# A change to a kernel

A Trainium2 kernel in raw Bass. Each change is traced through the code before it is run; then its result is given, and at the end why.

## The inputs

From the reference program:

~~~python
kernel_name = 'mk_xattn_ffn_d1_seqx_r2_d97cf2'
~~~

The reference program's inputs, by name, type and shape:

~~~text
x: float32 [8, 1024, 512]
ctx_1024: float32 [8, 2048, 512]
mask_BxS2_bf1: bool [8, 2048]
L0_xattn_Wq: float32 [512, 512]
L0_xattn_Wk: float32 [512, 512]
L0_xattn_Wv: float32 [512, 512]
L0_xattn_Wo: float32 [512, 512]
L0_xattn_bo: float32 [512]
L0_xattn_g1: float32 [512]
L0_xattn_b1: float32 [512]
L0_xattn_g2: float32 [512]
L0_xattn_b2: float32 [512]
L0_ffn_weight: float32 [512, 512]
L0_ffn_bias: float32 [512]
~~~

## The kernel

This version passes the check below. Parts that the changes do not touch are left out, as marked.

~~~python
from contextlib import ExitStack
import concourse.bass as bass
from concourse import mybir
F32, F16, F8, U8 = mybir.dt.float32, mybir.dt.float16, mybir.dt.float8e4, mybir.dt.uint8
ALU, ACT, AX = mybir.AluOpType, mybir.ActivationFunctionType, mybir.AxisListType
P = 128
def ds(start, n):
    return slice(start, start + n)
HALF = 512
EPS = 1e-5
MASK_K = MASK_Q = 60000.0
MAX_SCALE = 256.0
W_SCALE = 64.0
BLOCK = 32
# ... lines 15 to 18 left out
class Chain:
    def __init__(self, eng, sem, mark):
        self.eng, self.sem, self.mark, self.n = eng, sem, mark, 0
    def did(self, ins):
        ins.then_inc(self.sem, 1)
        self.n += 1
# ... lines 25 to 29 left out
def build(nc, x, ctx_in, mask, wqT, wkT, wvT, woT, bo, affine_in, w, wb, out):
    B, T, D = x.shape
    C = ctx_in.shape[1]
    H, HD = 16, D // 16
    CC = D // P
    G = H * HD // P
    J = P // HD
    assert (T, C, D, CC, G, J) == (1024, 2048, 512, 4, 4, 4)
    KT = C // P
    NU = 2 * G
    QT = HALF // P
    XCH, CCH = T // HALF, C // HALF
    NCH = XCH + CCH
    qk = lambda f: [("qk", f, i) for i in range(4)]
    vs = lambda f: [("v", f, i) for i in range(4)]
    FRONT = [p for f in range(NCH) for p in qk(f) + (vs(f) if XCH <= f < NCH - 2 else [])] + vs(NCH - 2) + vs(NCH - 1)
# ... lines 46 to 52 left out
    DURING = dict(zip(FRONT[-16:], [3, 3, 3, 3] + [3, 3, 3, 3] + [0, 3, 3, 3] + [4, 4, 4, 3]))
    TURN_AFTER = FRONT[-2]
    CALLS_FIRST = XCH
    NEXT_AT = (2, T // P - 1)
    CALLS = CCH + T // P + len(NEXT_AT)
    def call_x1(b, i):
# ... lines 59 to 64 stand in the diff
    TT = T // P
    split_dram = nc.dram_tensor("weights_split", [P, 3 * CC * D], F32, kind="Internal").ap()
    wd_dram = nc.dram_tensor("ffn_weights_quantised", [P, CC * D], F32, kind="Internal").ap()
    wo_dram = nc.dram_tensor("out_weights_split", [P, CC * D], F32, kind="Internal").ap()
    levels = nc.dram_tensor("levels", [2, HALF], F16, kind="Internal").ap()
    mask_dram = nc.dram_tensor("mask_rows", [B, C], F16, kind="Internal").ap()
    nc.disable_value_cache = True
    with ExitStack() as es:
        sb = lambda name, shape, dt: es.enter_context(nc.sbuf_tensor(name, shape, dt))
        sem = lambda name: es.enter_context(nc.semaphore(name))
        KA = sb("keys_stacked", [P, H * C], F16)
        QA = sb("queries_stacked", [P, NU * J * HALF], F16)
        V = sb("values", [P, KT * D], F32)
        WO, WD = (sb(f"w{n}T", [P, CC, D], F32) for n in "od")
        W3 = sb("wkT_wvT_wqT", [P, 3 * CC * D], F32)
        split = lambda t: t.bitcast(F16).rearrange("p (s c d) -> p s c d", s=2, c=CC)
        WK, WV, WQ = (split(W3[:, CC * D * i:CC * D * i + CC * D]) for i in range(3))
        R = sb("region", [P, 8192], F32)
        T4 = [split(R[:, 2048 * i:2048 * i + 2048]) for i in range(2)]
        XB = [t.rearrange("p (n d) -> p n d", n=4) for t in (R[:, 4096:6144], V[:, 12 * D:16 * D], V[:, 8 * D:12 * D])]
        chunk_tokens = lambda c: XB[(0, 1, 2, 0, 1, 0)[c]]
        PR = [R[:, 2048 * i:2048 * i + 2048] for i in range(4)]
        SUMS = [W3[:, J * HALF * i:J * HALF * (i + 1)] for i in range(3)] + \
            [sb("sums3", [P, J * HALF], F32)[:, :]] + [w_[:, :, :].rearrange("p c d -> p (c d)") for w_ in (WD, WO)]
        KS = [t.bitcast(F16).rearrange("p (s g t) -> p s g t", s=2, g=G) for t in (R[:, 6144:8192], SUMS[3])]
        AO = QA[:, :].bitcast(F32)
        AO_UNIT = J * HALF // 2
# ... lines 92 to 98 stand in the diff
        RL = sb("row_sums_inverse", [P, HALF], F32)
        TF = [RL[:, :], sb("tokens_full", [P, HALF], F32)[:, :]]
        TF_FIRST = [V[:, D * i:D * i + D] for i in (6, 7)]
        Y8 = [RL[:, P * i:P * i + P].bitcast(F8) for i in range(2)]
        bo_all, wb_all = V[:, 4 * D:5 * D], V[:, 5 * D:6 * D]
        ident = sb("ident", [P, P], F32)
        ones = sb("ones", [P, HD], F32)
        zeros = sb("zeros", [HD, P], F16)
        spare = sb("spare", [P, 4], F32)
        affine = sb("affine", [P, 4, CC], F32)
# ... lines 109 to 120 left out
        mT = [sb(f"max_rows{i}", [J * QT, P], F16) for i in range(2)]
        amax, qscale, inv64 = (sb(n, [P, NB], F32) for n in ("amax", "qscale", "inv64"))
        scale64 = [sb(f"scale64_{i}", [P, NB], F32) for i in range(2)]
        PS = es.enter_context(nc.psum_tensor("banks", [P, 8, HALF], F32))
        MXB = [PS[:, 0:2, :], PS[:, 2:4, :]]
        bank = lambda c: PS[:, c, :]
        OB, LB = bank(6), bank(7)
        PJB = [OB, LB]
        LEAD = 4
        out_bank = lambda i: bank((0, 1, 6, 7)[i % LEAD])
        turn_bank = lambda n: PS[0:J * QT, 7 if n == NU - 1 else 4, 0:P]
        def wide(n, tile):
            return n == NU - 1 or n == NU - 2 and tile >= 9
        def score_bank(n, tile, j):
            if wide(n, tile):
                slot = 4 * (KT * (n - NU + 2) + tile - 9) + j
                return bank((4, 5, 0, 1, 2, 3)[slot % 6]), 2 if slot < 2 else 6 if slot >= 6 else None
            if n == 0 and tile < 8:
                slot = 4 * tile + j + 1
                return bank((7, 4, 5)[slot % 3]), 3 if slot > 3 else None
            if tile < 4:
                return bank((7, 4, 5)[(4 * tile + j) % 3]), 3
            if tile < 8 or n == NU - 2:
                return bank(4 + j % 2), 3 if tile == 4 and j < 2 else 2
            slot = 4 * (tile - 8) + j + ((tile, j) >= (10, 2))
            return bank((7, 4, 5)[slot % 3]), 2 if tile == 10 and j >= 2 else 3
# ... lines 147 to 153 stand in the diff
        s_fs = sem("ffn_weights_stored")
        s_fl = sem("ffn_weights_loaded")
        s_tf = sem("full_tokens_copied")
        s_tl = sem("tokens_low_part")
        s_wr = sem("projection_weights_loaded")
        s_id = sem("ident_steps")
        s_cst = sem("constants_set")
        s_msk = sem("mask_steps")
        s_mdr = sem("mask_rows_stored")
# ... lines 163 to 189 left out
        s_wof = sem("full_out_weights_loaded")
        s_woh = sem("out_weights_high_part")
        s_wol = sem("out_weights_low_part")
        s_wos = sem("out_weights_stored")
# ... lines 194 to 208 left out
        s_xd = sem("quantised")
        s_rn = sem("x1_rstd_made")
        s_tt = sem("quantised_transposed")
        s_tc = sem("quantised_copied")
# ... lines 213 to 215 left out
        s_dve = sem("vector_chain")
        s_aparts = [sem(f"mark{i}") for i in range(3)]
        blk = es.enter_context(nc.Block())
        @blk.sync
        def _(e):
# ... lines 221 to 260 stand in the diff
                    e.wait_ge(s_tp, b * (CC * NCH) + CC * (turned + 1))
                    tokens(c, context_chunks(b)[:, c - XCH])
                def stack(c):
                    parts = (0, 0, 1) if c >= XCH else (0, 1, 0)
                    for h in range(2):
                        gs = slice(2 * h, 2 * h + 2)
                        e.wait_ge(s_k2, (b * NCH + c) * G + 2 * h + 2)
                        for i, part in enumerate(parts):
                            for j in range(J):
                                rows = ds(PARTS[j % 2][i], HD)
                                k0 = (c - XCH) * HALF
                                dst = KAv[rows, gs, j, k0:k0 + HALF] if c >= XCH else QAv[rows, gs, c, j, :]
                                e.dma_start(dst, KS[c % 2][HD * j:HD * j + HD, part, gs, :]).then_inc(s_kd[c % 2][h], 16)
                KAv = KA[:, :].rearrange("p (g j t) -> p g j t", g=G, j=J)
                QAv = QA[:, :].rearrange("p (g q j t) -> p g q j t", g=G, q=2, j=J)
                context_tokens(3, 0)
                for par in range(2):
# ... lines 278 to 285 stand in the diff
                                levels[1:2].rearrange("a (o t) -> a o t", o=1)
                                .broadcast_to([1, NU * J // 2, HALF])).then_inc(s_mk, 16)
                for c in range(NCH):
                    if c == 0:
                        context_tokens(4, 1)
# ... lines 291 to 296 stand in the diff
                            e.wait_ge(s_pv, (b * NU + NU - 2) * KT + 4 + 5)
                            e.dma_start(WOS, wo_dram).then_inc(s_wo, 16)
                        e.wait_ge(s_mc, b * NU + 2 * g + q + 1)
                        for par in range(2):
                            for a in range(2):
                                row = QA[MASK[par] + 1:MASK[par] + 2, ds(((2 * g + q) * J + 2 * a + par) * HALF, HALF)]
                                e.dma_start(row.rearrange("o (r p) -> o r p", p=P),
                                            mT[q][ds(8 * par + QT * a, QT), :]).then_inc(s_mr, 16)
                e.wait_ge(s_pv, b * (NU * KT) + (NU - 1) * KT + 6 + 4)
                for row, src in ((bo_all, bo), (wb_all, wb)):
                    e.dma_start(row, src.rearrange("(a n) -> a n", a=1).broadcast_to([P, D])).then_inc(s_xl[0], 16)
                e.wait_ge(s_pv, b * (NU * KT) + (NU - 1) * KT + 14 + 4)
                e.wait_ge(s_pr, 14 * (b * NU + NU) + 2)
                for h, (first, n) in enumerate(RESIDUAL):
                    e.dma_start(X1[:, ds(first, n), :], xb[:, first // 4, ds(first % 4, n), :]).then_inc(s_xl[h], 16)
                e.dma_start(SUMS[4], wd_dram).then_inc(s_fl, 16)
                e.wait_ge(s_pv, b * (NU * KT) + NU * KT + 4)
                if b + 1 < B:
                    for c in range(2):
                        tokens(c, x_chunks(b + 1)[:, c])
                    projection_weights()
                    tokens(XCH, context_chunks(b + 1)[:, 0])
                ob = out[ds(b, 1)].rearrange("a (i p) d -> p (a i) d", p=P)
# ... lines 320 to 322 left out
            e.wait_ge(s_out[0], B * 64)
            e.wait_ge(s_out[1], B * 64 + 16)
            for c in range(3):
                e.wait_ge(s_x[c], B * NCH // 3 * 16)
            e.wait_ge(s_wr, B * 16)
        @blk.gpsimd
        def _(e):
# ... lines 330 to 335 left out
            e.memset(zeros[:, P // 2:P], 0.0).then_inc(s_mxd, 2)
            for i, (s, n) in enumerate(((s_oc, 1), (s_on, 1), (s_an, 1), (s_out[1], 16))):
                e.memset(spare[:, i:i + 1], 0.0).then_inc(s, n)
            e.memset(mhalf[:, :], -0.5).then_inc(s_pr, 2)
            e.wait_ge(s_pr, 2)
# ... lines 341 to 357 stand in the diff
                    e.wait_ge(s_nx, (b + 1) * NCH + c)
                    e.tensor_tensor(rs[:, :], ve[:, :], mhalf[:, :], ALU.pow).then_inc(s_nr, 1)
                    e.wait_ge(s_nr, 2 * (b * XCH + c) + 1)
                    e.tensor_tensor(nb[:, :], mv[:, :, 0], rs[:, :], ALU.mult).then_inc(s_nr, 1)
                    e.wait_ge(s_nr, 2 * (b * XCH + c) + 2)
                    e.tensor_scalar(nb[:, :], nb[:, :], -1.0, None, ALU.mult).then_inc(s_rs, 1)
                def low_tokens(b, c, full, call=None, halfway=None):
                    for cc in range(CC):
                        e.wait_ge(s_te, b * (CC * NCH) + (CC * c + cc + 1))
                        e.tensor_tensor(T4[c % 2][:, 1, cc, :], full[cc % 2], T4[c % 2][:, 0, cc, :],
                                        ALU.subtract).then_inc(s_tl, 1)
# ... lines 369 to 374 left out
                for c in range(1, NCH):
                    low_tokens(b, c, TF, b * CALLS + (CALLS_FIRST + c + 2 - XCH) if c + 1 < NCH else None)
                for g in range(0, G):
                    for q in range(2):
                        n = b * NU + 2 * g + q
                        def pair(p, dst, halfway=None):
                            i = 2 * (p % 2)
                            for h in range(2):
                                half = ds(2 * HALF * h, 2 * HALF)
                                e.wait_ge(s_ex, n * (KT * J) + (2 * p + 1) * J + 2 * h + 4)
                                e.tensor_tensor(SUMS[dst][:, half], PR[i][:, half], PR[i + 1][:, half],
                                                ALU.add).then_inc(s_pr, 1)
# ... lines 387 to 391 left out
                        def merge(i, p, src):
# ... lines 393 to 395 left out
                            e.dma_start(SUMS[first], SUMS[src], accum_op=ALU.add).then_inc(s_acc, 16)
                        def merge_late(p, src):
                            e.wait_ge(s_pr, n * 14 + 2 + 2 * (p + 1))
                            e.dma_start(SUMS[second], SUMS[src], accum_op=ALU.add).then_inc(s_ac2, 16)
                        def merge_last():
                            e.wait_ge(s_ac2, (late - 1) * 16)
                            src = buffers(2 * g + q - 1)[2]
                            e.wait_ge(s_pr, n * 14 + 2)
                            e.dma_start(SUMS[second], SUMS[src], accum_op=ALU.add).then_inc(s_ac2, 16)
# ... lines 405 to 416 left out
                        def normalise():
                            e.wait_ge(s_inv, n - 1)
                            ao = AO[:, ds((2 * g + q - 2) * AO_UNIT, HALF)]
                            e.tensor_tensor(ao, ao, RL[:, :], ALU.mult).then_inc(s_an, 1)
                        e.wait_ge(s_pv, n * KT + 4 + (3 if g + q == 0 else 4))
                        pair(2, two, normalise if 2 * g + q >= 2 else None)
                        if g + q > 0:
                            e.wait_ge(s_ac2, late * 16)
                        pair(3, three)
# ... lines 426 to 432 stand in the diff
                        e.wait_ge(s_acc, (3 * n + 1) * 16)
                        pair(5, one)
                        merge(2, 3, three)
                        merge_late(5, one)
                        pair(6, two)
                        if 2 * g + q < NU - 2:
# ... lines 439 to 442 left out
                            for h in range(2):
                                half = ds(2 * HALF * h, 2 * HALF)
                                e.wait_ge(s_ex, n * (KT * J) + 15 * J + 2 * h + 4)
                                e.tensor_tensor(SUMS[5][:, half], PR[2][:, half], PR[3][:, half],
                                                ALU.add).then_inc(s_pt, 1)
                def out_bias(i):
                    for h, (first, n) in enumerate(RESIDUAL):
                        if i == first:
                            e.wait_ge(s_xl[h], b * 48 + 48 if h == 0 else b * 16 + 16)
                    e.tensor_tensor(X1[:, i, :], X1[:, i, :], bo_all, ALU.add).then_inc(s_xb, 1)
                def x1_rstd(i):
# ... lines 454 to 459 left out
                    e.tensor_scalar(shift[:, :], mv1[i % 2][:, 0:1], out[:, :], -1.0,
                                    ALU.mult, ALU.mult).then_inc(s_rs, 1)
                def full_size(i):
                    e.wait_ge(s_qd, b * TT + i + 1)
                    e.tensor_tensor(XD[i % 2].rearrange("p (k e) -> p k e", e=BLOCK),
                                    Y8[i % 2].rearrange("p (k e) -> p k e", e=BLOCK),
                                    scale64[i % 2][:, :].rearrange("p (k o) -> p k o", o=1)
                                    .broadcast_to([P, NB, BLOCK]), ALU.mult).then_inc(s_xd, 1)
                out_bias(0)
                out_bias(1)
                for i in range(TT + 1):
                    if i < TT:
                        x1_rstd(i)
                    if i > 0:
                        full_size(i - 1)
                        e.tensor_tensor(X1[:, i - 1, :], X1[:, i - 1, :], wb_all, ALU.add).then_inc(s_fb, 1)
                    if i + 2 < TT:
                        out_bias(i + 2)
                    if i == NEXT_AT[0] and b + 1 < B:
                        next_rstd(0)
                if b + 1 < B:
                    low_tokens(b + 1, 0, TF_FIRST, halfway=lambda: next_rstd(1))
        @blk.vector
        def _(e):
            ch = Chain(e, s_dve, s_aparts[2])
            sums_turned = TF[1].rearrange("p (k e) -> p k e", e=HD)
            def norm_stats(tiles, stats, mean_var, var, twice=False):
                for i, t in enumerate(tiles):
                    ch.did(e.bn_stats(stats[:, i, :], t))
                    if i == 1:
                        yield
                ch.settle_apart()
                for i in range(len(tiles)):
                    ch.did(e.bn_aggr(mean_var[:, i, :], stats[:, i, :]))
                ch.settle()
                if twice:
                    e.tensor_scalar(var, mean_var[:, :, 1], 1 + EPS, EPS * EPS, ALU.mult, ALU.add).then_inc(s_ve, 1)
                else:
                    e.tensor_scalar(var, mean_var[:, :, 1], EPS, None, ALU.add).then_inc(s_ve, 1)
            def centre(dst, src, mean, rstd):
                return e.tensor_scalar(dst, src, mean, rstd, ALU.subtract, ALU.mult)
            def token_stats(c, b, call):
                e.wait_ge(s_x[c % 3], b * (NCH // 3 * 16) + c // 3 * 16 + 16)
                if c >= XCH:
                    e.wait_ge(s_rs, call - 1)
                yield from norm_stats([chunk_tokens(c)[:, i, :] for i in range(4)], stats, mv, ve[:, :], c < XCH)
            def norm(c, b, call):
                tiles = [chunk_tokens(c)[:, i, :] for i in range(4)]
                twice = c < XCH
# ... lines 509 to 516 left out
            def fp6_small(t, y8, scale):
                tb = t.rearrange("p (k e) -> p k e", e=BLOCK)
                yb = y8.rearrange("p (k e) -> p k e", e=BLOCK)
                ch.did(e.tensor_reduce(amax[:, :], tb, AX.X, ALU.max, apply_absolute_value=True))
                ch.settle()
                ch.did(e.tensor_scalar(qscale[:, :], amax[:, :], 1.0 / FP6_MAX, SCALE_MIN, ALU.mult, ALU.max))
                ch.settle()
                ch.did(e.reciprocal(inv64[:, :], qscale[:, :]))
                ch.did(e.tensor_scalar(scale[:, :], qscale[:, :], FP8_STEP, None, ALU.mult))
                ch.settle()
                ch.did(e.tensor_scalar(inv64[:, :], inv64[:, :], 1.0 / FP8_STEP, None, ALU.mult))
                ch.settle_apart()
# ... lines 529 to 554 stand in the diff
                yield from norm(1, b, calls[1])
            for _ in queries_tokens(0, (1, 2)):
                pass
            for b in range(B):
                def low_part(f, i):
                    j = FRONT.index(("qk", f, i))
                    e.wait_ge(s_k1, b * (NCH * G) + G * f + i + 1)
                    e.scalar_tensor_tensor(KS[f % 2][:, 1, i, :], PJB[j % 2], 1.0 / W_SCALE, KS[f % 2][:, 0, i, :],
                                           ALU.mult, ALU.subtract).then_inc(s_k2, 1)
# ... lines 564 to 574 left out
                def unit(g, q, last):
# ... lines 576 to 578 left out
                    def invert_first(m):
                        e.wait_ge(s_on, m + 2)
                        ch.did(e.transpose(TF[1], RL[:, :]))
                        ch.settle()
                        ch.did(e.reciprocal(sums_turned[:, :, 0], sums_turned[:, :, 0]))
                    def invert_rest():
                        ch.settle()
                        e.transpose(RL[:, :].rearrange("p (k e) -> p k e", e=HD),
                                    sums_turned[:, :, 0:1].broadcast_to([P, HALF // HD, HD])).then_inc(s_inv, 1)
                    def normalise(m, n):
                        e.wait_ge(s_inv, m + 1)
                        ao = AO[:, ds(n * AO_UNIT, HALF)]
                        e.tensor_tensor(ao, ao, RL[:, :], ALU.mult).then_inc(s_an, 1)
                    def last_sums(m):
# ... lines 593 to 596 left out
                        def pair(p, dst):
                            i = 2 * (p % 2)
                            for h in range(2):
                                half = ds(2 * HALF * h, 2 * HALF)
                                made(2 * p + 1, h)
                                e.tensor_tensor(SUMS[dst][:, half], PR[i][:, half], PR[i + 1][:, half],
                                                ALU.add).then_inc(s_pr, 1)
                        def add(t, last_of_pair):
                            for h in range(2):
                                half = ds(2 * HALF * h, 2 * HALF)
                                made(t, h)
                                ins = e.tensor_tensor(SUMS[one][:, half], SUMS[one][:, half], PR[t % 4][:, half],
                                                      ALU.add)
                                if last_of_pair:
                                    ins.then_inc(s_pr, 1)
                                else:
                                    ch.did(ins)
                        def parts(u):
                            e.wait_ge(s_an, b * NU + u + 2)
                            ao = AO[:, ds(u * AO_UNIT, HALF)]
                            ch.did(e.tensor_copy(ao_part(u, 0), ao))
                            ch.settle()
                            e.tensor_tensor(ao_part(u, 1), ao, ao_part(u, 0), ALU.subtract).then_inc(s_al, 1)
# ... lines 620 to 639 left out
                        for p in (5, 6):
                            e.wait_ge(s_pr, m * 14 + 2 + 2 * p)
                            add(2 * p, False)
                            ch.settle()
                            add(2 * p + 1, True)
# ... lines 645 to 670 left out
                for j, (p, f, i) in enumerate(FRONT):
                    if j > 0 and FRONT[j - 1][0] == "qk":
                        low_part(*FRONT[j - 1][1:])
                    if p == "qk" and i == 0:
                        parts = iter(())
                        if f + 2 < NCH:
# ... lines 677 to 682 stand in the diff
                        done += 1
                        if done == NHEAD + 16:
                            maxima(0, 0, NHEAD + 16)
                for t in range(QT):
                    max_row(2 * NHEAD + 2 * t, 1, t)
# ... lines 688 to 692 left out
                parts = [token_stats(c, b + 1, call_next(b, NEXT_AT[c])) if b + 1 < B else iter(()) for c in range(XCH)]
                def x1_sum(i):
                    e.wait_ge(s_op, b * TT + i + 1)
                    e.wait_ge(s_xb, b * TT + i + 1)
                    e.scalar_tensor_tensor(X1[:, i, :], out_bank(i), 1.0 / W_SCALE, X1[:, i, :],
                                           ALU.mult, ALU.add).then_inc(s_x1, 1)
                def x1_stats(i):
                    e.wait_ge(s_x1, b * TT + i + 1)
                    ch.did(e.bn_stats(stats1[:, 0, :], X1[:, i, :]))
                def x1_variance(i):
# ... lines 703 to 705 left out
                    ch.settle()
                    ch.did(e.bn_aggr(mv1[i % 2][:, :], stats1[:, 0, :]))
                    ch.settle()
                    e.tensor_scalar(ve1[i % 2][:, :], mv1[i % 2][:, 1:2], EPS, None, ALU.add).then_inc(s_ve, 1)
                blocks = lambda t: t.rearrange("p (k e) -> p k e", e=BLOCK)
                def block_maxima(i):
                    e.wait_ge(s_nz, b * TT + i + 1)
                    ch.did(e.tensor_reduce(amax[:, :], blocks(XD[i % 2]), AX.X, ALU.max, apply_absolute_value=True))
                def block_scales(i):
                    if i >= 2:
                        e.wait_ge(s_xd, 4 + b * TT + i - 1)
                    ch.settle()
                    ch.did(e.tensor_scalar(scale64[i % 2][:, :], amax[:, :], FP8_STEP / FP6_MAX, FP8_STEP * SCALE_MIN,
                                           ALU.mult, ALU.max))
                def block_inverses(i):
                    ch.settle()
                    ch.did(e.reciprocal(inv64[:, :], scale64[i % 2][:, :]))
                def quantise(i):
                    ch.settle()
                    e.tensor_tensor(blocks(Y8[i % 2]), blocks(XD[i % 2]),
                                    inv64[:, :].rearrange("p (k o) -> p k o", o=1).broadcast_to([P, NB, BLOCK]),
                                    ALU.mult, saturate=False).then_inc(s_qd, 1)
                def y_tile(i):
                    e.wait_ge(s_ff, b * TT + i + 1)
                    e.wait_ge(s_fb, b * TT + i + 1)
                    e.tensor_tensor(X1[:, i, :], bank(4 + i % 2), X1[:, i, :], ALU.add).then_inc(s_y, 1)
                def last_part():
# ... lines 733 to 735 left out
                    e.tensor_tensor(ao_part(NU - 1, 1), AO[:, ds((NU - 1) * AO_UNIT, HALF)], ao_part(NU - 1, 0),
                                    ALU.subtract).then_inc(s_ll, 1)
                for i in range(TT + 3):
# ... lines 739 to 755 left out
                        for _ in parts[1]:
                            pass
                    if i >= 3:
                        y_tile(i - 3)
                    if 1 <= i <= NEXT_AT[0]:
# ... lines 761 to 780 stand in the diff
                        k = CC * c + cc
                        e.wait_ge(s_tp, b * (CC * NCH) + k + 1)
                        if k >= 2:
                            e.wait_ge(s_tl, b * (CC * NCH) + k - 1)
                        for dst, done in ((full[cc % 2], s_tf), (T4[buf][:, 0, cc, :], s_te)):
                            e.activation(dst, bank(first_bank + cc % 2), ACT.Identity,
                                         bias=affine[:, 2 * x_side + 1, cc:cc + 1],
                                         scale=affine[:, 2 * x_side, cc:cc + 1]).then_inc(done, 1)
                def centred(c, first, n):
                    e.wait_ge(s_rs, call_next(b, NEXT_AT[c]))
                    for i in range(first, first + n):
                        ins = e.activation(chunk_tokens(c)[:, i, :], chunk_tokens(c)[:, i, :], ACT.Identity,
                                           bias=nb[:, i:i + 1], scale=rs[:, i:i + 1])
                    if first + n == 4:
                        ins.then_inc(s_nx, 1)
                def high_part(f, i, j):
                    if f > 1 and i % 2 == 0:
                        e.wait_ge(s_kd[f % 2][i // 2], (b * NCH // 2 + f // 2) * (16 * 3 * J))
                    e.wait_ge(s_pj, b * len(FRONT) + j + 1)
                    e.activation(KS[f % 2][:, 0, i, :], PJB[j % 2], ACT.Copy, scale=1.0 / W_SCALE).then_inc(s_k1, 1)
                def value(f, i, j):
                    e.wait_ge(s_pj, b * len(FRONT) + j + 1)
                    e.activation(V[:, ds((4 * (f - XCH) + i) * D, D)], PJB[j % 2], ACT.Copy,
                                 scale=1.0 / W_SCALE).then_inc(s_vv, 1)
                def exps(m, k, u, halfway=None):
# ... lines 806 to 808 left out
                    for j in range(J):
# ... lines 810 to 816 left out
                        e.activation(PR[u % 4][:, j * HALF:j * HALF + HALF], score_bank(m % NU, kt, j)[0], ACT.Exp,
                                     scale=SCALE).then_inc(s_ex, 1)
                        if j == 1 and halfway:
                            halfway()
                def turned_maxima(n, buf):
                    e.wait_ge(s_mt, b * NU + n + 1)
                    e.activation(mT[buf][:, :], turn_bank(n), ACT.Copy, scale=1.0 / MAX_SCALE).then_inc(s_mc, 1)
                def unit(g, q, last):
# ... lines 825 to 828 left out
                    def row_sums(m, steps):
                        e.wait_ge(s_an, m + 1)
                        e.wait_ge(s_pv, m * KT + 4 + steps)
                        e.activation(RL[:, :], LB, ACT.Copy).then_inc(s_on, 1)
# ... lines 833 to 848 left out
                    def outputs():
# ... lines 850 to 853 left out
                        e.activation(AO[:, ds(n * AO_UNIT, HALF)], OB, ACT.Copy).then_inc(s_oc, 1)
                    if not end:
                        exps(m + 1, 0, 0, outputs)
                    else:
                        outputs()
                        row_sums(m, KT)
                        e.wait_ge(s_an, m + 2)
                        e.activation(ao_part(n, 0), AO[:, ds(n * AO_UNIT, HALF)], ACT.Copy).then_inc(s_lh, 1)
# ... lines 862 to 867 stand in the diff
                            if f == 0 and i + 1 == TURN_AT:
                                e.wait_ge(s_out[1], b * 64 + 16)
                            turned(b, f + 1, (f + 1) % 2, int(f + 1 < XCH), range(CC // 2 * (i + 1 - TURN_AT), CC // 2 * (i + 2 - TURN_AT)))
                    else:
                        value(f, i, j)
# ... lines 873 to 880 left out
                for i in range(TT + 2):
                    if i >= 2:
                        k = i - 2
                        e.wait_ge(s_tt, 4 + b * TT + k + 1)
                        if k >= 2:
                            e.wait_ge(s_ff, b * TT + k - 1)
                        e.activation(XDT[k % 2], bank(2 + k % 2).rearrange("p (c t) -> p c t", c=CC),
                                     ACT.Copy).then_inc(s_tc, 1)
                    if i < TT:
                        e.wait_ge(s_rs, call_x1(b, i))
                        e.activation(XD[i % 2], X1[:, i, :], ACT.Identity, bias=nb1[i % 2][:, :],
                                     scale=rs1[i % 2][:, :]).then_inc(s_nz, 1)
                    if i in (4, 5) and b + 1 < B:
# ... lines 894 to 896 left out
                    if i >= TT and b + 1 < B:
                        turned(b + 1, 0, 0, 1, range(2 * (i - TT), 2 * (i - TT) + 2), TF_FIRST, 6)
                if b + 1 < B:
                    centred(1, 0, 4)
                apart(e, s_aparts[1])
        @blk.tensor
        def _(e):
            def turn(dst, src):
                for i in range(4):
# ... lines 906 to 918 stand in the diff
                    if c == 1 and b > 0:
                        e.wait_ge(s_y, b * TT)
                    for cc in range(CC):
                        k = CC * c + cc
                        if k >= 2:
                            e.wait_ge(s_te, b * (CC * NCH) + k - 1)
                        turn(bank(first_bank + cc % 2), lambda i: chunk_tokens(c)[:, i, cc * P:cc * P + P]).then_inc(s_tp, 1)
                        yield
                def contract(bank, lhs, rhs):
                    for cc in range(CC):
                        mm = e.matmul(bank, lhs(cc), rhs(cc), start=(cc == 0), stop=(cc == CC - 1))
                    return mm
                def contract_split(bank, lhs, rhs, beside, turning):
                    for cc in range(CC):
                        for i, (p, r) in enumerate(((0, 0), (0, 1), (1, 0))):
                            mm = e.matmul(bank, lhs(p, cc), rhs(r, cc), start=(cc == 0 and i == 0),
                                          stop=(cc == CC - 1 and i == 2))
                        next(beside, None)
                        if cc % 2 == 0:
                            next(turning, None)
                    return mm
                def front():
# ... lines 941 to 947 stand in the diff
                            if d in (0, NHEAD):
                                c = XCH + CCH // 2 if d == 0 else NCH
                                for parity in range(2):
                                    e.wait_ge(s_kd[parity][0], (b * NCH // 2 + c // 2) * (16 * 3 * J))
                            if d == 0:
                                e.wait_ge(s_mk, 16 * H + b * 64 + 64)
                            r, u = HEAD[d % NHEAD]
                            e.wait_ge(s_mxd, b * NH + (d + 1))
# ... lines 956 to 961 stand in the diff
                            p2, f2, i2 = FRONT[j - 2]
                            if p2 == "qk":
                                e.wait_ge(s_k2, b * (NCH * G) + G * f2 + i2 + 1)
                            else:
                                e.wait_ge(s_vv, b * KT + 4 * (f2 - XCH) + i2 + 1)
                        tok = T4[f % 2]
                        if p == "qk" and i == TURN_AT and f + 1 < NCH:
                            turns = turn_chunk(b, f + 1)
                        turning = turns if p == "qk" and i - TURN_AT in (0, 1) and f + 1 < NCH else iter(())
                        beside = head(done, DURING.get((p, f, i), 0))
                        done += DURING.get((p, f, i), 0)
                        if p == "qk":
                            W = WK if f >= XCH else WQ
# ... lines 975 to 983 left out
                def max_pair(parity, g, q, r, h, loaded=False):
                    a, t, c = piece(r, h)
                    for i in range(2):
                        rows = ds(2 * HD * i, HD + 1)
                        dst = MXB[parity][:, i, :]
                        queries = QA[rows, ds(((2 * g + q) * J + 2 * a + i) * HALF + t * P, P)]
                        keys = KA[rows, ds((g * J + 2 * a + i) * C + c * HALF, HALF)]
# ... lines 991 to 1129 left out
                for parity in range(2):
                    e.wait_ge(s_kd[parity][1], (b + 1) * NCH // 2 * (16 * 3 * J))
# ... lines 1132 to 1154 left out
                def turn_quantised(k):
                    e.wait_ge(s_xd, 4 + b * TT + k + 1)
                    if k >= 2:
                        e.wait_ge(s_tc, 4 + b * TT + k - 1)
                    turn(bank(2 + k % 2), lambda c: XD[k % 2][:, c * P:c * P + P]).then_inc(s_tt, 1)
                def ffn(k):
                    e.wait_ge(s_tc, 4 + b * TT + k + 1)
# ... lines 1162 to 1165 left out
                    contract(bank(4 + k % 2), lambda cc: XDT[k % 2][:, cc, :],
                             lambda cc: WD[:, cc, :]).then_inc(s_ff, 1)
# ... lines 1168 to 1208 left out
~~~

## The check

Each version is built for the chip and then run in the instruction-level simulator with its race detector on. The run must end, and the outputs must be finite and agree with the reference within bounds. A version can fail by a data race, a semaphore race, a deadlock, NaN or inf, wrong values, a read of memory that it has not written, or a refusal by the build. The simulator fills memory that was never written with NaN and refuses most reads of bytes that still belong to an earlier tile. The race detector takes semaphore waits and drains, with what follows from them, as order. Queue order serves between TensorE's matmuls and transposes, except in the row-tile case below; on another engine it does not order a compute instruction's write after an earlier compute instruction's read, whatever the distance. It also counts as data races, when nothing orders them, two engines on one PSUM bank and 32-partition quadrant, reads included; two matmuls from different row tiles of one tiling mode into one bank and quadrant; and two Pool instructions in which different Q7 cores both read or both write the same 16 partitions, the cores being counted from each operand's start partition. A wait on an engine's compute instruction covers its earlier compute instructions. Most reads of SBUF or PSUM bytes last written under another tensor's name are refused, padding included.

## Change 1, to the kernel above

~~~diff
--- before.py
+++ after.py
@@ -59,6 +59,7 @@
         return b * CALLS + CALLS_FIRST + CCH + i + 1 + (sum(a < i for a in NEXT_AT) if b + 1 < B else 0)
     call_next = lambda b, i: call_x1(b, i) + 1
     TURN_AT = 1
+    WO_SPLIT_AT = ("qk", 5, 0)
     NB = D // BLOCK
     RESIDUAL = ((0, 1), (1, 1), (2, 2), (4, 4))
     SCALE = float(HD) ** -0.5
@@ -92,7 +93,14 @@
         ao_part = lambda n, part: QA[:, ds(n * 2 * AO_UNIT + AO_UNIT + part * HALF, HALF)]
         WOS = WO[:, :, :].rearrange("p c d -> p (c d)")
         WOP = split(WOS)
-        WO_FIRST = split(AO[:, 2 * AO_UNIT:4 * AO_UNIT])
+        WO_FIRST = split(WD[:, :, :].rearrange("p c d -> p (c d)"))
+        KAF = KA[:, :].bitcast(F32)
+        SPLIT = KAF[:, 0:3 * CC * D]
+        SPLIT_ORDER = (2, 0, 1)
+        MASK_U8 = KAF[0:B, 4 * CC * D:4 * CC * D + C // 4].bitcast(U8)
+        MASK_ROWS = KAF[0:B, 5 * CC * D:5 * CC * D + C // 2].bitcast(F16)
+        W_FULL = WO[:, :, :]
+        W_SMALL = WD[:, CC - 1, D - P:D].bitcast(F8)
         X1 = R[:, 0:4096].rearrange("p (i d) -> p i d", i=TT)
         XD = [V[:, D * i:D * i + D] for i in range(2)]
         XDT = [V[:, D * (2 + i):D * (3 + i)].rearrange("p (c t) -> p c t", c=CC) for i in range(2)]
@@ -147,7 +155,9 @@
         def buffers(n):
             return [(0, 1, 2, 3, 4), (3, 1, 0, 2, 4), (2, 1, 3, 0, 4)][n % 3]
         s_w = sem("weights_loaded")
-        s_wf = sem("full_projection_weights_loaded")
+        s_wf = [sem(f"full_projection_weights_loaded{i}") for i in range(3)]
+        s_wq = sem("query_weights_split_and_copied")
+        s_ww = sem("ffn_weights_full_loaded")
         s_wh = sem("weights_high_part")
         s_wl = sem("weights_low_part")
         s_wd = sem("split_weights_stored")
@@ -221,40 +231,40 @@
             x_chunks = lambda b: x[ds(b, 1)].rearrange("a (c n p) d -> p (a c) n d", p=P, n=4)
             def tokens(c, src):
                 e.dma_start(chunk_tokens(c), src).then_inc(s_x[c % 3], 16)
-            for i, src in enumerate((wkT, wvT, wqT)):
+            context_chunks = lambda b: ctx_in[ds(b, 1)].rearrange("a (c n p) d -> p (a c) n d", p=P, n=4)
+            def projection_weights():
+                e.dma_start(W3[:, :], split_dram).then_inc(s_wr, 16)
+            for i in SPLIT_ORDER:
                 e.dma_start(W3[:, CC * D * i:CC * D * i + CC * D].rearrange("p (c d) -> p c d", c=CC),
-                            src.rearrange("(c p) n -> p c n", p=P)).then_inc(s_wf, 16)
-            e.dma_start(XB[0], w.rearrange("(n p) c -> p n c", p=P)).then_inc(s_w, 16)
-            e.dma_start(R[0:B, 0:C // 4].bitcast(U8), mask).then_inc(s_w, 16)
+                            (wkT, wvT, wqT)[i].rearrange("(c p) n -> p c n", p=P)).then_inc(s_wf[i], 16)
+                if i == SPLIT_ORDER[0]:
+                    tokens(0, x_chunks(0)[:, 0])
             e.dma_start(affine[:, :, :], affine_in).then_inc(s_w, 16)
+            e.dma_start(MASK_U8, mask).then_inc(s_w, 16)
             tokens(1, x_chunks(0)[:, 1])
-            e.dma_start(WO[:, :, :], woT.rearrange("(c p) n -> p c n", p=P)).then_inc(s_wof, 16)
+            e.wait_ge(s_wl, 1)
+            q_cols = ds(2 * CC * D, CC * D)
+            e.dma_start(W3[:, q_cols], SPLIT[:, q_cols]).then_inc(s_wq, 16)
+            tokens(XCH, context_chunks(0)[:, 0])
             e.wait_ge(s_wl, 3)
-            e.dma_start(split_dram, V[:, 0:3 * CC * D]).then_inc(s_wd, 16)
-            e.wait_ge(s_tt, 4)
-            tokens(0, x_chunks(0)[:, 0])
-            e.wait_ge(s_tc, 4)
-            e.dma_start(wd_dram, SUMS[4]).then_inc(s_fs, 16)
-            e.wait_ge(s_msk, 2)
-            e.dma_start(mask_dram, R[0:B, 1024:1024 + C // 2].bitcast(F16)).then_inc(s_mdr, 16)
+            e.dma_start(W3[:, 0:2 * CC * D], SPLIT[:, 0:2 * CC * D]).then_inc(s_wr, 16)
+            e.dma_start(split_dram, SPLIT).then_inc(s_wd, 16)
+            e.dma_start(W_FULL, w.rearrange("(n p) c -> p n c", p=P)).then_inc(s_ww, 16)
+            e.wait_ge(s_msk, 1)
+            e.dma_start(mask_dram, MASK_ROWS).then_inc(s_mdr, 16)
             e.wait_ge(s_cst, 2)
             e.dma_start(levels.rearrange("(a r) c -> a r c", a=1),
                         QA[0:1, 0:2 * HALF].rearrange("a (r c) -> a r c", r=2)).then_inc(s_mdr, 16)
             e.wait_ge(s_mdr, 32)
+            e.wait_ge(s_wq, 16)
+            e.wait_ge(s_wr, 16)
+            e.wait_ge(s_wd, 16)
             for par in range(2):
                 for a in range(H // 2):
                     e.dma_start(KA[MASK[par] + 1:MASK[par] + 2, ds((2 * a + par) * C, C)]
                                 .rearrange("p (o t) -> p o t", t=HALF),
                                 levels[0:1].rearrange("a (o t) -> a o t", o=1)
                                 .broadcast_to([1, C // HALF, HALF])).then_inc(s_mk, 16)
-            def projection_weights():
-                e.dma_start(W3[:, :], split_dram).then_inc(s_wr, 16)
-            context_chunks = lambda b: ctx_in[ds(b, 1)].rearrange("a (c n p) d -> p (a c) n d", p=P, n=4)
-            e.wait_ge(s_wol, 1)
-            e.dma_start(wo_dram, AO[:, 2 * AO_UNIT:4 * AO_UNIT]).then_inc(s_wos, 16)
-            e.wait_ge(s_wd, 16)
-            projection_weights()
-            tokens(XCH, context_chunks(0)[:, 0])
             for b in range(0, B):
                 xb = x_chunks(b)
                 def context_tokens(c, turned):
@@ -278,8 +288,6 @@
                     e.dma_start(KA[MASK[par]:MASK[par] + 1, :].rearrange("p (a j t) -> p a j t", j=2, t=C)[:, :, par],
                                 mask_dram[ds(b, 1), :].rearrange("b (o t) -> b o t", o=1)
                                 .broadcast_to([1, H // 2, C])).then_inc(s_mk, 16)
-                if b == 0:
-                    e.wait_ge(s_wos, 16)
                 for par in range(2):
                     e.dma_start(QA[MASK[par]:MASK[par] + 1, :]
                                 .rearrange("p (a j t) -> p a j t", j=2, t=HALF)[:, :, par],
@@ -291,6 +299,14 @@
                     if c == 2:
                         context_tokens(5, 3)
                     stack(c)
+                    if b == 0 and c == 3:
+                        e.wait_ge(s_tt, 4)
+                        e.wait_ge(s_tc, 4)
+                        e.dma_start(wd_dram, SUMS[4]).then_inc(s_fs, 16)
+                        e.dma_start(WO[:, :, :], woT.rearrange("(c p) n -> p c n", p=P)).then_inc(s_wof, 16)
+                    if b == 0 and c == NCH - 1:
+                        e.wait_ge(s_wol, 1)
+                        e.dma_start(wo_dram, SUMS[4]).then_inc(s_wos, 16)
                 for g in range(0, NU // 2):
                     for q in range(2):
                         if 2 * g + q == NU - 1:
@@ -341,17 +357,11 @@
             e.memset(QA[0:1, 0:HALF], MAX_SCALE).then_inc(s_cst, 1)
             e.memset(QA[0:1, HALF:2 * HALF], MASK_Q).then_inc(s_cst, 1)
             e.wait_ge(s_cst, 2)
-            e.wait_ge(s_w, 16 * 3)
-            e.tensor_copy(R[0:B, 2048:2048 + C], R[0:B, 0:C // 4].bitcast(U8)).then_inc(s_msk, 1)
-            e.wait_ge(s_msk, 1)
-            e.tensor_scalar(R[0:B, 1024:1024 + C // 2].bitcast(F16), R[0:B, 2048:2048 + C], MASK_K, -MASK_K,
-                            ALU.mult, ALU.add).then_inc(s_msk, 1)
             def rstd(count, var=ve, out=rs):
                 e.wait_ge(s_ve, count)
                 e.tensor_tensor(out[:, :], var[:, :], mhalf[:, 0:var.shape[1]], ALU.pow).then_inc(s_rs, 1)
             for c in range(CALLS_FIRST):
                 rstd(c + 1)
-            e.wait_ge(s_mdr, 32)
             for b in range(0, B):
                 def next_rstd(c):
                     e.wait_ge(s_ve, call_next(b, NEXT_AT[c]))
@@ -426,7 +436,7 @@
                         merge(1, 2, two)
                         e.wait_ge(s_pv, n * KT + 4 + 6)
                         if g + q == 0:
-                            e.wait_ge(s_fs, 16)
+                            e.wait_ge(s_wos, 16)
                             if b > 0:
                                 e.wait_ge(s_ff, b * TT)
                         pair(4, second)
@@ -529,26 +539,21 @@
                 return e.tensor_tensor(yb, tb, inv64[:, :].rearrange("p (k o) -> p k o", o=1)
                                        .broadcast_to([P, NB, BLOCK]), ALU.mult, saturate=False)
             def fp6(t):
-                ch.did(fp6_small(t, Y8[0], scale64[0]))
+                ch.did(fp6_small(t, W_SMALL, scale64[0]))
                 ch.settle_apart()
-                tb, yb = (v.rearrange("p (k e) -> p k e", e=BLOCK) for v in (t, Y8[0]))
+                tb, yb = (v.rearrange("p (k e) -> p k e", e=BLOCK) for v in (t, W_SMALL))
                 return e.tensor_tensor(tb, yb, scale64[0][:, :].rearrange("p (k o) -> p k o", o=1)
                                        .broadcast_to([P, NB, BLOCK]), ALU.mult)
-            e.wait_ge(s_wf, 48)
-            for i in range(3):
-                e.wait_ge(s_wh, i + 1)
-                vi = split(V[:, CC * D * i:CC * D * (i + 1)])
-                e.scalar_tensor_tensor(vi[:, 1, :, :].rearrange("p c d -> p (c d)"), W3[:, CC * D * i:CC * D * (i + 1)],
-                                       W_SCALE, vi[:, 0, :, :].rearrange("p c d -> p (c d)"),
+            e.wait_ge(s_w, 16 * 2)
+            e.tensor_scalar(MASK_ROWS, MASK_U8, MASK_K, -MASK_K, ALU.mult, ALU.add).then_inc(s_msk, 1)
+            for n, i in enumerate(SPLIT_ORDER):
+                e.wait_ge(s_wf[i], 16)
+                e.wait_ge(s_wh, n + 1)
+                part = split(SPLIT[:, CC * D * i:CC * D * (i + 1)])
+                e.scalar_tensor_tensor(part[:, 1, :, :].rearrange("p c d -> p (c d)"),
+                                       W3[:, CC * D * i:CC * D * (i + 1)], W_SCALE,
+                                       part[:, 0, :, :].rearrange("p c d -> p (c d)"),
                                        ALU.mult, ALU.subtract).then_inc(s_wl, 1)
-            e.wait_ge(s_w, 16 * 3)
-            for n in range(4):
-                fp6(XB[0][:, n, :]).then_inc(s_xd, 1)
-            e.wait_ge(s_wof, 16)
-            e.wait_ge(s_woh, 1)
-            e.scalar_tensor_tensor(WO_FIRST[:, 1, :, :].rearrange("p c d -> p (c d)"), WOS, W_SCALE,
-                                   WO_FIRST[:, 0, :, :].rearrange("p c d -> p (c d)"),
-                                   ALU.mult, ALU.subtract).then_inc(s_wol, 1)
             def queries_tokens(b, calls):
                 yield from norm(0, b, calls[0])
                 yield
@@ -677,6 +682,15 @@
                             parts = norm(f + 2, b, b * CALLS + (CALLS_FIRST + f + 3 - XCH))
                     if p == "qk":
                         next(parts, None)
+                    if b == 0 and (p, f) == ("v", 2):
+                        if i == 0:
+                            e.wait_ge(s_ww, 16)
+                        fp6(W_FULL[:, i, :]).then_inc(s_xd, 1)
+                    if b == 0 and (p, f, i) == WO_SPLIT_AT:
+                        e.wait_ge(s_woh, 1)
+                        e.scalar_tensor_tensor(WO_FIRST[:, 1, :, :].rearrange("p c d -> p (c d)"), WOS, W_SCALE,
+                                               WO_FIRST[:, 0, :, :].rearrange("p c d -> p (c d)"),
+                                               ALU.mult, ALU.subtract).then_inc(s_wol, 1)
                     for _ in range(DURING.get((p, f, i), 0)):
                         r, u = HEAD[done % NHEAD]
                         reduce_half(done, done % 2, u, r, done // NHEAD)
@@ -761,20 +775,12 @@
                         next(parts[0], None)
         @blk.scalar
         def _(e):
-            e.wait_ge(s_wf, 48)
-            for i in range(3):
-                vi = split(V[:, CC * D * i:CC * D * (i + 1)])
-                e.activation(vi[:, 0, :, :].rearrange("p c d -> p (c d)"), W3[:, CC * D * i:CC * D * (i + 1)],
+            for i in SPLIT_ORDER:
+                e.wait_ge(s_wf[i], 16)
+                part = split(SPLIT[:, CC * D * i:CC * D * (i + 1)])
+                e.activation(part[:, 0, :, :].rearrange("p c d -> p (c d)"), W3[:, CC * D * i:CC * D * (i + 1)],
                              ACT.Copy, scale=W_SCALE).then_inc(s_wh, 1)
-            for n in range(4):
-                e.wait_ge(s_tt, n + 1)
-                e.activation(WD[:, :, n * P:n * P + P], PS[:, n % 2, :].rearrange("p (c t) -> p c t", c=CC),
-                             ACT.Copy).then_inc(s_tc, 1)
-            e.wait_ge(s_wof, 16)
-            e.wait_ge(s_cst, 2)
-            e.activation(WO_FIRST[:, 0, :, :].rearrange("p c d -> p (c d)"), WOS, ACT.Copy,
-                         scale=W_SCALE).then_inc(s_woh, 1)
-            e.wait_ge(s_mdr, 32)
+            e.wait_ge(s_w, 16 * 2)
             for b in range(0, B):
                 def turned(b, c, buf, x_side, ccs=range(CC), full=TF, first_bank=4):
                     for cc in ccs:
@@ -862,6 +868,15 @@
                 if b == 0:
                     turned(0, 0, 0, 1, range(CC), TF_FIRST, 6)
                 for j, (p, f, i) in enumerate(FRONT):
+                    if b == 0 and (p, f) == ("qk", 3):
+                        e.wait_ge(s_tt, i + 1)
+                        e.activation(WD[:, :, i * P:i * P + P], PS[:, i % 2, :].rearrange("p (c t) -> p c t", c=CC),
+                                     ACT.Copy).then_inc(s_tc, 1)
+                    if b == 0 and (p, f, i) == WO_SPLIT_AT:
+                        e.wait_ge(s_wof, 16)
+                        e.wait_ge(s_fs, 16)
+                        e.activation(WO_FIRST[:, 0, :, :].rearrange("p c d -> p (c d)"), WOS, ACT.Copy,
+                                     scale=W_SCALE).then_inc(s_woh, 1)
                     if p == "qk":
                         high_part(f, i, j)
                         if 0 <= i + 1 - TURN_AT < 2 and f + 1 < NCH:
@@ -906,13 +921,6 @@
                     mm = e.transpose(dst[:, i * P:i * P + P], src(i), ident[:, :])
                 return mm
             e.wait_ge(s_id, 2)
-            for n in range(4):
-                e.wait_ge(s_xd, n + 1)
-                if n >= 2:
-                    e.wait_ge(s_tc, n - 1)
-                turn(bank(n % 2), lambda c: XB[0][:, n, c * P:c * P + P]).then_inc(s_tt, 1)
-            e.wait_ge(s_tc, 4)
-            e.wait_ge(s_w, 16 * 3)
             for b in range(0, B):
                 def turn_chunk(b, c, first_bank=4):
                     e.wait_ge(s_nx, b * NCH + c + 1)
@@ -941,7 +949,10 @@
                     if b == 0:
                         for _ in turn_chunk(0, 0, 6):
                             pass
-                    e.wait_ge(s_wr, b * 16 + 16)
+                    if b == 0:
+                        e.wait_ge(s_wq, 16)
+                    else:
+                        e.wait_ge(s_wr, b * 16 + 16)
                     done = 0
                     def head(first, n):
                         for d in range(first, first + n):
@@ -956,6 +967,15 @@
                             max_pair(d % 2, 0, u, r, d // NHEAD)
                             yield
                     for j, (p, f, i) in enumerate(FRONT):
+                        if b == 0 and (p, f, i) == ("qk", XCH, 0):
+                            e.wait_ge(s_wr, 16)
+                        if b == 0 and (p, f) == ("qk", 3):
+                            e.wait_ge(s_xd, i + 1)
+                            if i >= 2:
+                                e.wait_ge(s_tc, i - 1)
+                            turn(bank(i % 2), lambda c: W_FULL[:, i, c * P:c * P + P]).then_inc(s_tt, 1)
+                        if b == 0 and (p, f, i) == FRONT[-16]:
+                            e.wait_ge(s_tc, 4)
                         if p == "qk" and i == 0:
                             e.wait_ge(s_tl, b * (CC * NCH) + CC * (f + 1))
                         if j >= 2:
~~~

### Trace

1. The hunks, in order:
- `WO_SPLIT_AT` is added.
- `WO_FIRST` moves from AO to WD. New views of KA: `SPLIT`, `MASK_U8`, `MASK_ROWS`. `W_FULL` is WO, and `W_SMALL` is the last 128 words of WD.
- `s_wf` becomes three semaphores; `s_wq` and `s_ww` are added.
- The sync prologue is rewritten: weights, tokens, W3 refilled from SPLIT, mask store, waits before the KA rows. The `s_wos` wait before the QA mask rows goes. After stack(3) and stack(5), the `wd_dram` store, WO load and `wo_dram` store appear.
- Pool loses the mask conversion and its `s_mdr` wait; pair(4) waits `s_wos`, not `s_fs`.
- Vector does the mask, the splits into KA, fp6 at ("v",2), and the out-weight split at ("qk",5,0).
- Scalar does the splits, WD copies at ("qk",3), and the high part at ("qk",5,0).
- PE does its four turns at ("qk",3), with new waits on `s_wq`, `s_wr`, `s_tc`.

2. KA views. KA has 16*2048 F16, so KAF has 16384 words. SPLIT covers 0..6143, MASK_U8 8192..8703 (2048 bytes), MASK_ROWS 10240..11263 (2048 F16). They are disjoint and inside. W_SMALL is 128 words = 512 F8 = D. Shapes fit. All are bitcasts of KA or WD, so the written name stays the same.

3. Splits. Scalar waits `s_wf[i]`, writes part 0, increments `s_wh`. Vector waits `s_wf[i]` and `s_wh` n+1, writes part 1, increments `s_wl`. The order (2,0,1) is the same on both. Is W3's query third overwritten early? Sync waits `s_wl` 1, which follows both reads of that third. The other two thirds wait `s_wl` 3. Each `s_wf[i]` counts one DMA, so the Trainium skill's warning about two transfers filling one count does not bite. Closed.

4. `s_wr`: one 16 for b=0 from the W3[0:2] copy, then one from `projection_weights()` for each later batch; the final wait `B * 16` holds. PE uses WQ for f<2 after `s_wq` 16, and WK/WV from ("qk",2,0) after `s_wr` 16. Closed.

5. Overwriting KA. The first printed KA row writes come after waits on `s_mdr` 32, `s_wq`, `s_wr`, `s_wd`. All DMA reads of SPLIT are then complete, MASK_ROWS is stored, and MASK_U8's reader finished before `s_msk` 1. Vector and Scalar touches of SPLIT precede `s_wl` 3. Lines 330 to 335 on Pool are left out; nothing printed touches KA there.

6. `s_w`: two DMAs now, waits `16 * 2` on Vector and Scalar, total 32. PE's dropped wait loses nothing, since the affine is read by Scalar only. The mask conversion takes u8 into F16 in SBUF on Vector, which is legal.

7. Dropped `s_mdr` waits on Pool and Scalar. They guarded mask bytes in R, now in KA. T4, XB[0] and KS lie in R, with no mask there. V no longer holds split weights, so chunk 2 into V[8D:12D] and TF_FIRST in V[6D:8D] need no wait on the split store. The QA levels are read before `s_mdr` 32, and sync itself writes QA afterwards. Closed.

8. FRONT has 40 entries: qk0 0-3, qk1 4-7, qk2 8-11, v2 12-15, qk3 16-19, v3 20-23, qk4 24-27, qk5 28-31, v4, v5. FRONT[-16] is index 24, ("qk",4,0). So fp6 runs on Vector at 12-15, and the turns on PE at 16-19.

9. fp6 hazards. Vector waits `s_ww` 16 at i=0. Within one tile the chain settles between steps. Does tile 1 overwrite `scale64[0]` or W_SMALL while tile 0's last product, counted on `s_xd` and not on the chain, still reads? Tile 1's reduction comes after it and is settled before `qscale`, and a wait on an engine's compute instruction covers its earlier compute instructions. Tile 1's first reduction writes only amax, last read in a step already settled. Closed.

10. W_SMALL against WD. Scalar's copy i writes columns i*128..i*128+127 of each c. Only i=3, c=3 overlaps W_SMALL. It waits `s_tt` 4, PE's turn 3 waited `s_xd` 4, so the last fp6 is complete. Copies 0..2 are disjoint from it.

11. Deadlock at ("qk",3). PE at 16: `s_xd` 1, turn into bank 0. Scalar at 16: `s_tt` 1, copy, `s_tc` 1, high_part(3,0), then `turned` cc 0,1, which need PE's turning at 17. PE at 17: `s_xd` 2, turn into bank 1, value 15 already made by Scalar, contract with turning. That releases Scalar. Scalar at 17: `s_tt` 2, copy, `s_tc` 2, then waits cc 2,3 from PE at 18. PE at 18 needs `s_tc` 1 and low part 16; Vector can make it. PE at 19 needs `s_tc` 2, met. No cycle.

12. Banks. Turns use banks 0 and 1; chunk turns use 4 and 5; projections 6 and 7. Turn 2 waits `s_tc` 1, so bank 0 is read out. Maxima use banks 0-3 from index 24, and PE waits `s_tc` 4 there first. Batch 1 skips these turns. No two engines meet in a bank.

13. WD store and WO load. After stack(3), sync waits `s_tt` 4 and `s_tc` 4, stores WD, and loads woT into WO. PE's reads of W_FULL end at `s_tt` 4, and Vector's writes precede `s_xd`. Stack(3) needs only qk3 low parts, which do not need the out weights; so Scalar's wait on `s_wof` and `s_fs` at index 28 is met before stack(4) matters.

14. WO_FIRST in WD. Scalar waits `s_wof` and `s_fs`, writes part 0; Vector waits `s_woh`, writes part 1; sync after stack(5) waits `s_wol` and stores. Vector's read of WOS sits behind `s_woh`, thus behind `s_wof`. Closed.

15. Who waits for the DRAM copies before reading them? `wd_dram`: sync waited `s_wol`, which follows Scalar's `s_fs`. `wo_dram`: sync no longer waits `s_wos` directly. Pool waits `s_wos` before pair(4), whose `s_pr` increments stand before PR slots 0 and 1 may be refilled. The load sits behind `s_pv` of unit NU-2, so that chain covers it provided the exps wait on `s_pr`; that wait is in lines 810 to 816, left out. SUMS[4]'s first Pool write is after `s_wos`, since the old `s_fs` guard stood at the same place. SUMS[5] comes later in that same unit, after `pair(6, two)`.

16. Offsets: `s_xd`, `s_tt` and `s_tc` still reach 4 before the later `4 + b * TT` waits. Five names replace one; the total is not printed in full.

17. The riskiest new access is Scalar's fourth WD copy over W_SMALL, closed by `e.wait_ge(s_xd, i + 1)` on PE followed by `e.wait_ge(s_tt, i + 1)`. Next is the `wo_dram` reload, ordered through `s_pr` and `s_pv`. No fault was found in the printed lines; the forecast is a pass, with the left-out lines as the remaining risk.

Verdict before the run: it passes the check (chance of passing: 80 in 100).

### Result

The version passed the check. It also gave the right result on a Trainium2 chip.

## Why change 1 passed

A near version deadlocked:

~~~text
DeadlockException: Deadlock detected!
simulate(): machine quiescent with 52 timeline(s) still parked — deadlock:
  core 0 I-14244: parked on SemWait { wait: SyncWait { sync_type: semaphore, id: 132, ant_name: Some("stacked_rows_stored0_0"), wait_mode: sem_ge_imm, wait_value: Some(192), wait_reg: None }, receive_overhead_ns: 4 }
  core 0 I-2063: parked on SemWait { wait: SyncWait { sync_type: semaphore, id: 127, ant_name: Some("transposed_copied"), wait_mode: sem_ge_imm, wait_value: Some(13), wait_reg: None }, receive_overhead_ns: 35 }
[cut]
~~~

From that version to this one:

~~~diff
--- before.py
+++ after.py
@@ -289,6 +289,4 @@
                                 mask_dram[ds(b, 1), :].rearrange("b (o t) -> b o t", o=1)
                                 .broadcast_to([1, H // 2, C])).then_inc(s_mk, 16)
-                if b == 0:
-                    e.wait_ge(s_wos, 16)
                 for par in range(2):
                     e.dma_start(QA[MASK[par]:MASK[par] + 1, :]
~~~

The easiest place to break is the sync queue. The out weights are now stored late: `e.dma_start(wo_dram, SUMS[4]).then_inc(s_wos, 16)` is issued after `stack(5)`, behind `e.wait_ge(s_wol, 1)`.

The near version still had `if b == 0: e.wait_ge(s_wos, 16)` before the QA mask rows, ahead of every `stack(c)`. That increment comes only from a DMA issued later on the same engine, so sync waits on itself. The code decides the case: a queue cannot pass a wait whose sole printed increment lies behind it.

The message fits. "stacked_rows_stored0_0" at 192 is likely `high_part(2, 0)` on `s_kd[0][0]`: (0 + 1) * 16 * 3 * 4 = 192, and `stack(0)` was never issued. "transposed_copied" at 13 is likely `s_te` for chunk 3, which Scalar makes after that `high_part`. The sync wait itself is not in the printed part of the message.

Before the change the store was issued before that wait, and the wait kept the QA rows from landing on `WO_FIRST` in AO. `WO_FIRST` now lies in WD, so the wait protects nothing there. Pool's `e.wait_ge(s_wos, 16)` before `pair(4, second)` takes over for the store's source. Its wait stands on another engine, so sync can reach the store.

The trace in hindsight. No step isolates the deciding point. Step 1 lists the removed wait, step 13 follows the sync queue through `stack(3)`, and step 15 says "sync no longer waits `s_wos` directly", but none says that keeping the wait would stop sync before its own store. Step 11 tests deadlock only at ("qk", 3).

Step 7 is false in "T4, XB[0] and KS lie in R": `KS[0]` does, `KS[1]` is `SUMS[3]`, the separate "sums3". The mask no longer lies in either. Step 12's "chunk turns use 4 and 5" misses chunk 0, which `turn_chunk(0, 0, 6)` turns through banks 6 and 7 before the loop over `FRONT`; at ("qk", 3) the banks are as the step says.

Step 15 rested on left-out exps waits, step 5 on unseen Pool lines, and step 9 on the unprinted settle code. The pass settles these doubts for the simulator, with the semaphore total of step 16; the chip run gave the right result too.

To carry over. When a DMA store is moved later on its issuing queue, check each wait on its semaphore: one left earlier on that same queue deadlocks if its sole increment lies behind it, and it can go if the bytes it guarded have moved or another wait covers them.
